# A change to a kernel

A Trainium2 kernel in raw Bass. Each change is traced through the code before it is run; then its result is given, and at the end why.

## The inputs

From the reference program:

~~~python
kernel_name = 'mk_decoder_postln_d2_seqx_r4_4818c7'
~~~

The reference program's inputs, by name, type and shape:

~~~text
x: float32 [32, 128, 256]
ctx_1024: float32 [32, 128, 256]
L0_attn_Wg: float32 [256, 256]
L0_attn_bg: float32 [256]
L0_attn_Wv: float32 [256, 256]
L0_attn_bv: float32 [256]
L0_attn_Wo: float32 [256, 256]
L0_attn_bo: float32 [256]
L0_xattn_Wq: float32 [256, 256]
L0_xattn_bq: float32 [256]
L0_xattn_Wk: float32 [256, 256]
L0_xattn_bk: float32 [256]
L0_xattn_Wv: float32 [256, 256]
L0_xattn_bv: float32 [256]
L0_xattn_Wo: float32 [256, 256]
L0_xattn_bo: float32 [256]
L0_ffn_w_int8: int32 [256, 256]
L0_ffn_weight_scale: float32 []
L0_ffn_bias: float32 [256]
L1_attn_ln_w: float32 [256]
L1_attn_ln_b: float32 [256]
L1_attn_v_w: float32 [512, 256]
L1_attn_v_b: float32 [512]
L1_attn_mx_w: float32 [1152, 256]
L1_attn_mx_b: float32 [1152]
L1_attn_h_w: float32 [256, 512]
L1_attn_h_b: float32 [256]
L1_attn_qk_gamma: float32 [2, 128]
L1_attn_qk_beta: float32 [2, 128]
L1_attn_ema_delta: float32 [256, 16, 1]
L1_attn_ema_alpha: float32 [256, 16, 1]
L1_attn_ema_beta: float32 [256, 16, 1]
L1_attn_ema_gamma: float32 [256, 16]
L1_attn_ema_omega: float32 [256]
L1_attn_rb_alpha: float32 [1, 128]
L1_attn_rb_beta: float32 [1, 128]
L1_xattn_Wq: float32 [1024, 256]
L1_xattn_bq: float32 [1024]
L1_xattn_Wk: float32 [1024, 256]
L1_xattn_bk: float32 [1024]
L1_xattn_Wv: float32 [1024, 256]
L1_xattn_bv: float32 [1024]
L1_xattn_Wo: float32 [256, 1024]
L1_xattn_bo: float32 [256]
L1_ffn_router_w: float32 [8, 256]
L1_ffn_w1: float32 [8, 256, 1024]
L1_ffn_w2: float32 [8, 1024, 256]
~~~

## The kernel

This version passes the check below. Parts that the changes do not touch are left out, as marked.

~~~python
import math
from contextlib import ExitStack
import numpy as np
import concourse.bass as bass
from concourse import mybir
F32 = mybir.dt.float32
BF16 = mybir.dt.bfloat16
I32 = mybir.dt.int32
U32 = mybir.dt.uint32
ALU = mybir.AluOpType
ACT = mybir.ActivationFunctionType
AX = mybir.AxisListType
P = 128
B, S, D = 32, 128, 256
TILES = B * S // P
H = 16
HALF = H // 2
HD = D // H
LN_EPS = 1e-5
def pipeline(eng, rounds, unroll, steps, depth=2):
# ... lines 21 to 35 left out
def item_done(eng, sem, n, inc=1):
    eng.wait_ge(sem, (n + 1) * inc)
def slot_free(eng, sem, n, depth, inc=1):
    if type(n) is int and n < depth:
        return
    eng.wait_ge(sem, (n + (1 - depth)) * inc)
class Kit:
    def __init__(self, nc, stack, name):
        self.nc, self.stack, self.name, self.sems = nc, stack, name, []
    def sb(self, name, shape, dt=F32):
        return self.stack.enter_context(self.nc.sbuf_tensor(f"{self.name}_{name}", shape, dt))
    def ps(self, name, shape, dt=F32):
        return self.stack.enter_context(self.nc.psum_tensor(f"{self.name}_{name}", shape, dt))
    def sem(self, name):
        handle = self.stack.enter_context(self.nc.semaphore(f"{self.name}_{name}"))
        self.sems.append(handle.num)
        return handle
# ... lines 53 to 58 left out
            def _(sp):
                for first, last in zip(firsts, lasts):
                    sp.sem_clear(range(first, last + 1))
def bcast(row, n=P):
    return row.partition_broadcast(n)
# ... lines 64 to 76 left out
        kit = Kit(nc, stack, "l0a")
# ... lines 78 to 81 left out
        ln = kit.sb("ln", [P, TILES, H])
# ... lines 83 to 87 left out
        kit = Kit(nc, stack, "l0ap")
        w = kit.sb("w", [P, 2, 2 * D])
        bias = kit.sb("bias", [P, 2 * D])
        x = kit.sb("x", [P, 2, D])
        xt = kit.sb("xt", [P, 2, D])
        sq = kit.sb("sq", [P, 2, D])
        inv = kit.sb("inv", [P, TILES, H])
        lo = kit.sb("lo", [P, TILES, H])
        ps_t = [kit.ps(f"ps_t{u}", [P, D]) for u in range(2)]
        ps_gv = [kit.ps(f"ps_gv{u}", [P, 2 * D]) for u in range(2)]
        w_loaded, b_loaded, made = kit.sem("w_loaded"), kit.sem("b_loaded"), kit.sem("ident_made")
        x_loaded = [kit.sem(f"x_loaded{u}") for u in range(2)]
# ... lines 100 to 105 left out
            def _(sp):
                sp.dma_start(w[:, :, :], wgv.rearrange("(k p) n -> p k n", p=P)).then_inc(w_loaded, 16)
                sp.dma_start(bias[:, :], bcast(bgv)).then_inc(b_loaded, 16)
                def load(k, u):
                    slot_free(sp, xt_ready, 2 * k + u, 2)
                    sp.dma_start(x[:, u, :], x_in[2 * k + u, :, :]).then_inc(x_loaded[u], 16)
                pipeline(sp, TILES // 2, 2, [(0, load)])
# ... lines 113 to 157 left out
                def sum_squares(k, u):
                    n = 2 * k + u
                    item_done(dve, squared, n)
                    dve.tensor_reduce(n2[:, n, :], sq[:, u, :].rearrange("p (h d) -> p h d", h=H),
                                      AX.X, ALU.add).then_inc(summed, 1)
# ... lines 163 to 180 left out
        kit = Kit(nc, stack, "l0ah")
# ... lines 182 to 199 left out
        st = kit.sb("st", [P, 2, 6, HALF])
# ... lines 201 to 364 left out
                def store(k, u):
                    item_done(sp, normalised, 2 * k + u)
                    sp.dma_start(att_out[k, :, u * P:(u + 1) * P], o[:, u, :, :].rearrange("p h d -> p (h d)")).then_inc(o_stored[u], 16)
# ... lines 368 to 373 left out
        self.stats = kit.sb("ln_stats", [P, 2, 6])
        self.mv = kit.sb("ln_mv", [P, 2, 2])
        self.ve = kit.sb("ln_ve", [P, 2, 1])
        self.rstd = kit.sb("ln_rstd", [P, 2, 1])
        self.half = kit.sb("ln_half", [P, 1])
        self.spare = kit.sb("ln_spare", [P, 1])
        self.eps = kit.sb("ln_eps", [P, 1])
        self.half_set = kit.sem("ln_half_set")
        self.stats_done, self.mv_done = kit.sem("ln_stats_done"), kit.sem("ln_mv_done")
        self.ve_done, self.rstd_done = kit.sem("ln_ve_done"), kit.sem("ln_rstd_done")
    def preset(self, pool):
        pool.memset(self.half[:, :], -0.5).then_inc(self.half_set, 1)
        pool.memset(self.eps[:, :], LN_EPS).then_inc(self.half_set, 1)
        pool.wait_ge(self.half_set, 2)
# ... lines 388 to 394 left out
    def root(self, pool, n, u, normed):
        item_done(pool, self.mv_done, n)
        pool.tensor_tensor(self.ve[:, u, :], self.mv[:, u, 1:2], self.eps[:, :], ALU.add).then_inc(self.ve_done, 1)
        item_done(pool, self.ve_done, n)
        slot_free(pool, normed, n, 2)
        pool.tensor_tensor(self.rstd[:, u, :], self.ve[:, u, :], self.half[:, :], ALU.pow).then_inc(self.rstd_done, 1)
    def apply(self, dve, out, r, n, u, normed):
        item_done(dve, self.rstd_done, n)
        dve.tensor_scalar(out, r, self.mv[:, u, 0:1], self.rstd[:, u, :], ALU.subtract, ALU.mult).then_inc(normed, 1)
def attention_output(nc, name, att, w, bo, x_in, x_out):
    feats = att.shape[2]
    chunks = feats // P
    with ExitStack() as stack:
        kit = Kit(nc, stack, name)
        ident = kit.sb("ident", [P, P])
        wo = kit.sb("wo", [P, chunks, D])
        bias = kit.sb("bias", [P, D])
        a = kit.sb("a", [P, 2, feats])
        at = kit.sb("at", [P, 2, feats])
        x = kit.sb("x", [P, 2, D])
        xb = kit.sb("xb", [P, 2, D])
        r = kit.sb("r", [P, 2, D])
        y = kit.sb("y", [P, 2, D])
        ps_t = [kit.ps(f"ps_t{u}", [P, feats]) for u in range(2)]
        ps_y = [kit.ps(f"ps_y{u}", [P, D]) for u in range(2)]
        w_loaded, b_loaded, made = kit.sem("w_loaded"), kit.sem("b_loaded"), kit.sem("ident_made")
        a_loaded = [kit.sem(f"a_loaded{u}") for u in range(2)]
        x_loaded = [kit.sem(f"x_loaded{u}") for u in range(2)]
        stored = [kit.sem(f"stored{u}") for u in range(2)]
        transposed, at_copied, projected = kit.sem("transposed"), kit.sem("at_copied"), kit.sem("projected")
        x_biased, residual_done, normed = kit.sem("x_biased"), kit.sem("residual_done"), kit.sem("normed")
        norm = NormSteps(kit)
        with nc.Block() as block:
# ... lines 428 to 431 left out
                def load(k, u):
                    n = 2 * k + u
                    slot_free(sp, transposed, n, 2)
                    sp.dma_start(a[:, u, :], att[n, :, :]).then_inc(a_loaded[u], 16)
                    slot_free(sp, x_biased, n, 2)
                    sp.dma_start(x[:, u, :], x_in[n, :, :]).then_inc(x_loaded[u], 16)
# ... lines 438 to 466 left out
                def store(k, u):
                    n = 2 * k + u
                    item_done(act, normed, n)
                    act.dma_start(x_out[n, :, :], y[:, u, :]).then_inc(stored[u], 16)
# ... lines 471 to 478 left out
                def bias_x(k, u):
                    n = 2 * k + u
                    item_done(pool, x_loaded[u], k, 16)
                    slot_free(pool, residual_done, n, 2)
                    pool.tensor_tensor(xb[:, u, :], x[:, u, :], bias[:, :], ALU.add).then_inc(x_biased, 1)
                def root(k, u):
                    norm.root(pool, 2 * k + u, u, normed)
                pipeline(pool, TILES // 2, 2, [(1, root), (0, bias_x)])
            @block.vector
            def _(dve):
# ... lines 489 to 496 left out
                def apply(k, u):
                    n = 2 * k + u
                    slot_free(dve, stored[u], k, 1, 16)
                    norm.apply(dve, y[:, u, :], r[:, u, :], n, u, normed)
                pipeline(dve, TILES // 2, 2, [(0, residual), (1, apply)])
        kit.clear_semaphores()
def l0_xattn(nc, x_in, ctx, wq, wk, wv, bq, bk, bv, att_out):
    with ExitStack() as stack:
        kit = Kit(nc, stack, "l0x")
        ident = kit.sb("ident", [P, P])
        identb = kit.sb("identb", [P, P], BF16)
# ... lines 508 to 520 left out
        st = kit.sb("st", [P, 2, 2, HALF])
        o = kit.sb("o", [P, 2, HALF, HD])
        ps_t = kit.ps("ps_t", [P, 4, P])
# ... lines 524 to 535 left out
        with nc.Block() as block:
# ... lines 537 to 547 left out
            def _(sp):
# ... lines 549 to 556 left out
                def load(k, b):
                    for c, src in enumerate((x_in, ctx)):
                        slot_free(sp, xct_ready, k, 2)
                        sp.dma_start(xc[:, b, c, :], src[k, :, :]).then_inc(xc_loaded[c][b], 16)
                def store(n, k, b, u):
                    item_done(sp, normalised, n)
                    sp.dma_start(att_out[k, :, u * P:(u + 1) * P],
                                 o[:, u, :, :].rearrange("p h d -> p (h d)")).then_inc(o_stored[u], 16)
# ... lines 565 to 568 left out
            def _(pe):
# ... lines 570 to 618 left out
                def apply(n, k, b, u):
# ... lines 620 to 632 left out
            def _(act):
# ... lines 634 to 637 left out
                def copy_xct(k, b):
                    item_done(act, xct_ready, k)
                    slot_free(act, v_projected, k, 2)
                    act.activation(xct[:, b, :, :].rearrange("p a n -> p (a n)"),
                                   ps_t[:, :, :].rearrange("p a n -> p (a n)"), ACT.Copy).then_inc(xct_copied, 1)
                def exponentials(n, k, b, u):
                    item_done(act, shifted, n)
                    slot_free(act, high_transposed, n, 2)
                    act.activation(e[:, u, :, :], sx[:, u, :, :], ACT.Exp, scale=HD ** -0.5).then_inc(exped, 1)
                def copy_et(n, k, b, u):
                    item_done(act, low_transposed, n)
                    slot_free(act, applied, n, 2)
                    act.activation(et[:, u, 0:4, :], ps_e[:, :, :], ACT.Copy).then_inc(et_low_copied, 1)
                pipeline(act, TILES // 2, 4, [(2, per_unit(copy_et)), (0, per_tile(copy_xct)), (1, per_unit(exponentials))])
            @block.vector
            def _(dve):
# ... lines 654 to 662 left out
                def add_kv(k, b):
# ... lines 664 to 666 left out
                    dve.tensor_tensor(va[:, b, :, 0:HD], ps_t[:, 0:2, :].rearrange("p a (h d) -> p (a h) d", d=HD),
                                      b_v[:, :].rearrange("p (h d) -> p h d", d=HD), ALU.add).then_inc(v_biased, 1)
                def shift(n, k, b, u):
                    item_done(dve, scored, n)
                    dve.tensor_reduce(st[:, u, 0, :], ps_s[:, :, 0:2, :], AX.X, ALU.max).then_inc(maxed, 1)
                    item_done(dve, maxed, n)
                    slot_free(dve, exped, n, 2)
                    dve.tensor_tensor(sx[:, u, :, :].rearrange("p (r g) j -> p r g j", g=2), ps_s[:, :, 0:2, :],
                                      st[:, u, 0, :].rearrange("p (r g) -> p r g", g=2).unsqueeze(3).to_broadcast([P, 4, 2, P]),
                                      ALU.subtract).then_inc(shifted, 1)
# ... lines 677 to 680 left out
                def normalise(n, k, b, u):
                    item_done(dve, applied, n)
                    po = ps_o[:, 0:HALF * (HD + 1)].rearrange("p (h d) -> p h d", d=HD + 1)
                    dve.reciprocal(st[:, u, 1, :], po[:, :, HD]).then_inc(rowsum_inv, 1)
                    item_done(dve, rowsum_inv, n)
                    slot_free(dve, o_stored[u], k, 1, 16)
                    dve.tensor_tensor(o[:, u, :, :], po[:, :, 0:HD], spread(st[:, u, 1, :], HD), ALU.mult).then_inc(normalised, 1)
# ... lines 688 to 695 stand in the diff
        identb = kit.sb("identb", [P, P], BF16)
# ... lines 697 to 905 stand in the diff
        kit = Kit(nc, stack, "mc")
        prm = kit.sb("prm", [P, 3, 2, NE])
        gm = kit.sb("gm", [P, 2, NE])
        om = kit.sb("om", [P, 2])
        pa = kit.sb("pa", [P, 2, 2, NE])
        q = kit.sb("q", [P, 3, 2, NE])
        cf = kit.sb("cf", [P, 2, 2, NE])
# ... lines 913 to 921 left out
        ps = [kit.ps(f"ps{i}", [P, 4, BM]) for i in range(2)]
        names = ("loaded", "x_loaded", "sig_done", "pa_done", "q_done", "log_done", "coef_done", "lag_set", "arg_done",
                 "exp_done", "prod_done", "k_done", "pad_zeroed", "pad_done", "pad_stored", "t_zeroed", "t_loaded",
                 "convolved", "activated", "stored")
        (loaded, x_loaded, sig_done, pa_done, q_done, log_done, coef_done, lag_set, arg_done,
         exp_done, prod_done, k_done, pad_zeroed, pad_done, pad_stored, t_zeroed, t_loaded,
         convolved, activated, stored) = (kit.sem(n) for n in names)
        with nc.Block() as block:
            @block.sync
            def _(sp):
# ... lines 932 to 935 left out
                for g in range(G):
                    sp.dma_start(xg[L * g:L * g + L, :, :], xn[:, :, CH * g:CH * g + CH]).then_inc(x_loaded, 16)
# ... lines 938 to 947 left out
                for g in range(G):
                    sp.dma_start(mx_out[:, :, CH * g:CH * g + CH], o[L * g:L * g + L, :, :]).then_inc(stored, 16)
                sp.wait_ge(stored, 16 * G)
            @block.gpsimd
            def _(pool):
                pool.iota(lag[:, :], pattern=[[1, L]], base=0, channel_multiplier=0,
                          allow_small_or_imprecise_dtypes=True).then_inc(lag_set, 1)
                pool.memset(kp[:, :, 0:L - 1], 0.0).then_inc(pad_zeroed, 1)
                pool.memset(t[:, :, :], 0.0).then_inc(t_zeroed, 1)
# ... lines 957 to 969 left out
            def _(dve):
# ... lines 971 to 980 left out
                for h in range(2):
                    ins = dve.tensor_tensor(arg[:, h, :, :], q[:, 2, h, :].unsqueeze(2).to_broadcast([P, NE, L]),
# ... lines 983 to 986 left out
                for h in range(2):
                    ins = dve.tensor_tensor(kr[:, h, :, :], ex[:, h, :, :],
# ... lines 989 to 1007 left out
def mega_attn(nc, x_in, xn_in, mx_in, m, x_out):
    G = 4
    NG, GP = TILES // G, G * P
    XT = 3
    with ExitStack() as stack:
        kit = Kit(nc, stack, "ma")
# ... lines 1014 to 1034 left out
        x2 = kit.sb("x2", [P, 2, G, D])
# ... lines 1036 to 1043 left out
        st = kit.sb("st", [P, 3, G])
# ... lines 1045 to 1047 left out
        stats = kit.sb("stats", [P, G, 6])
        mv = kit.sb("mv", [P, 2, G, 2])
        ve, rstd = kit.sb("ve", [P, G]), kit.sb("rstd", [P, 2, G])
        half, eps = kit.sb("half", [P, G]), kit.sb("eps", [P, G])
        ps_t = [kit.ps(f"ps_t{i}", [P, 4, P]) for i in range(2)]
# ... lines 1053 to 1068 left out
        xin_loaded = [[kit.sem(f"{c}_loaded{u}") for u in range(2)] for c in ("xn", "mx")]
        x_loaded = [kit.sem(f"x_loaded{u}") for u in range(3)]
        stored = [kit.sem(f"stored{u}") for u in range(2)]
# ... lines 1072 to 1074 left out
        rows = [(b_v, m["bv"]), (b_uh, m["buh"]), (b_h, m["bh"])]
        W_LOADS = 16 * (len(loads) + len(rows) + 5)
        with nc.Block() as block:
            @block.sync
            def _(sp):
                def load(g):
                    slot_free(sp, xt_ready, g, 2, 4)
                    for c, src in ((1, mx_in), (0, xn_in)):
                        for t in range(G):
                            sp.dma_start(xin[:, g % 2, c, t, :], tiles(src)[G * g + t, :, :, :]).then_inc(xin_loaded[c][g % 2], 16)
# ... lines 1085 to 1089 left out
                def store(g):
                    for t in range(G):
                        item_done(sp, normed, G * g + t)
                        sp.dma_start(tiles(x_out)[G * g + t, :, :, :], y[:, g % 2, t, :]).then_inc(stored[g % 2], 16)
# ... lines 1094 to 1122 left out
                def root(g):
                    item_done(pool, mv_done, g, G)
                    pool.tensor_tensor(ve[:, :], mv[:, g % 2, :, 1], eps[:, :], ALU.add).then_inc(ve_done, 1)
                    item_done(pool, ve_done, g)
                    slot_free(pool, normed, g, 2, G)
                    pool.tensor_tensor(rstd[:, g % 2, :], ve[:, :], half[:, :], ALU.pow).then_inc(rstd_done, 1)
# ... lines 1129 to 1409 left out
def l1_xattn(nc, x_in, ctx, w, att_out):
    W, QH = 64, 4
# ... lines 1412 to 1418 left out
        kit = Kit(nc, stack, "l1x")
# ... lines 1420 to 1431 left out
        st = kit.sb("st", [P, 2, 2, QH])
        o = kit.sb("o", [P, 2, QH, W])
        ps_t = kit.ps("ps_t", [P, 4, P])
# ... lines 1435 to 1450 left out
            def _(pool):
                identity_f32(nc, pool, ident, made)
# ... lines 1453 to 1459 left out
                def load(t, b):
                    for c, src in enumerate((x_in, ctx)):
                        slot_free(sp, xct_ready, t, 2)
                        sp.dma_start(xc[:, b, c, :], src[t, :, :]).then_inc(xc_loaded[c][b], 16)
                def store(n, t, b, j, s):
                    item_done(sp, normalised, n)
                    sp.dma_start(att_out[t, :, QF * j:QF * j + QF],
                                 o[:, s, :, :].rearrange("p h d -> p (h d)")).then_inc(o_stored[s], 16)
# ... lines 1468 to 1567 left out
EXPERTS, FFN, TOPK = 8, 1024, 2
# ... lines 1569 to 1572 left out
        kit = Kit(nc, stack, "moe")
# ... lines 1574 to 1579 left out
def moe_route(nc, x_in, router, acc, gate, slot, expert):
    N = TILES * EXPERTS
    with ExitStack() as stack:
        kit = Kit(nc, stack, "mr")
# ... lines 1584 to 1590 left out
        before = kit.sb("before", [P, EXPERTS, EXPERTS])
# ... lines 1592 to 1595 left out
        at = kit.sb("at", [P, GROUPS])
        cnt = kit.sb("cnt", [P, EXPERTS])
        grp = kit.sb("grp", [P, EXPERTS])
        sums = kit.sb("sums", [P, EXPERTS, EXPERTS])
# ... lines 1600 to 1613 left out
        ps_t = [kit.ps(f"ps_t{u}", [P, 2, P]) for u in range(2)]
# ... lines 1615 to 1621 left out
        LOAD = 4
        x_loaded = [kit.sem(f"x_loaded{i}") for i in range(TILES // LOAD)]
# ... lines 1624 to 1642 left out
            def _(sp):
                sp.dma_start(rw[:, :, :], router.rearrange("(k p) n -> p k n", p=P)).then_inc(w_loaded, 16)
                for i in range(TILES // LOAD):
                    sp.dma_start(acc[:, LOAD * i:LOAD * i + LOAD, :],
                                 x_in[LOAD * i:LOAD * i + LOAD, :, :].rearrange("t p d -> p t d")).then_inc(x_loaded[i], 16)
# ... lines 1648 to 1689 left out
                def then(ins):
                    ins.then_inc(step, 1)
                    count[0] += 1
                    dve.wait_ge(step, count[0])
# ... lines 1694 to 1749 left out
def moe_experts(nc, w12, acc, gate, slot, expert, xs, xs_zeroed, ys, x_out):
    FC, Q, WB, XB, HB, YB = FFN // P, GROUP // P, 6, 4, 4, 4
    W2 = 2 * FFN
    with ExitStack() as stack:
        kit = Kit(nc, stack, "me")
# ... lines 1755 to 1762 left out
        stats = kit.sb("stats", [P, TILES, 6])
        mv = kit.sb("mv", [P, TILES, 2])
        std = kit.sb("std", [P, TILES])
        rstd = kit.sb("rstd", [P, TILES])
        eps = kit.sb("eps", [P, 1])
        out = kit.sb("out", [P, YB, D])
        ps_t = [kit.ps(f"ps_t{i}", [P, 2, GROUP]) for i in range(2)]
        ps_h = [kit.ps(f"ps_h{i}", [P, 2, GROUP]) for i in range(HB)]
        ps_y = [kit.ps(f"ps_y{i}", [P, 2 * D]) for i in range(Q)]
# ... lines 1772 to 1775 left out
        w_loaded = [kit.sem(f"w_loaded{i}") for i in range(WB)]
# ... lines 1777 to 1779 left out
        stored = [kit.sem(f"stored{i}") for i in range(YB)]
        with nc.Block() as block:
# ... lines 1782 to 1800 left out
            def _(sp):
# ... lines 1802 to 1812 left out
                def store(t):
                    item_done(sp, normed, t)
                    sp.dma_start(x_out[t, :, :], out[:, t % YB, :]).then_inc(stored[t % YB], 16)
# ... lines 1816 to 1848 left out
            def _(act):
# ... lines 1850 to 1854 left out
                def store_y(j):
                    item_done(act, y_copied, j, Q)
                    act.dma_start(ys[GROUP * j:GROUP * j + GROUP, :].rearrange("(q p) d -> p q d", p=P),
                                  yo[:, j % 2, :, :]).then_inc(yo_stored[j % 2], 16)
                unrolled(GROUPS, [(0, gelu), (2, store_y)])
                act.wait_ge(eps_set, 1)
                def root(b):
                    at = slice(YB * b, YB * b + YB)
                    act.wait_ge(mv_done, YB * (b + 1))
                    act.activation(std[:, at], mv[:, at, 1], ACT.Sqrt, bias=eps[:, :]).then_inc(std_done, 1)
                unrolled(TILES // YB, [(0, root)])
            @block.vector
            def _(dve):
# ... lines 1868 to 1889 left out
                def invert(b):
                    at = slice(YB * b, YB * b + YB)
                    item_done(dve, std_done, b)
                    dve.reciprocal(rstd[:, at], std[:, at]).then_inc(rstd_done, 1)
                def apply(t):
# ... lines 1895 to 1898 left out
                    dve.tensor_scalar(out[:, t % YB, :], acc[:, t, :], mv[:, t, 0:1], rstd[:, t:t + 1],
                                      ALU.subtract, ALU.mult).then_inc(normed, 1)
                unrolled(TILES, [(0, combine), (YB + 2, apply)])
        kit.clear_semaphores()
def unrolled(count, steps):
    for s in range(count + max(lag for lag, _ in steps)):
        for lag, f in steps:
            if 0 <= s - lag < count:
                f(s - lag)
GROUP = 256
GROUPS = (TOPK * B * S - EXPERTS) // GROUP + EXPERTS
MAX_GROUPS = B * S // GROUP
SLOTS = GROUPS * GROUP
def zero_rows(nc, kit, xs):
    zero = kit.sb("zero", [P, D])
    zero_set, zeroed = kit.sem("zero_set"), kit.sem("zeroed")
    with nc.Block() as block:
        @block.vector
        def _(dve):
            dve.memset(zero[:, :], 0.0).then_inc(zero_set, 1)
        @block.sync
        def _(sp):
            sp.wait_ge(zero_set, 1)
            sp.dma_start(xs.rearrange("(p n) d -> p n d", p=P),
                         zero[:, :].unsqueeze(1).to_broadcast([P, SLOTS // P, D])).then_inc(zeroed, 16)
    return zeroed
def decoder(nc, t, out):
    with ExitStack() as stack:
        decoder_stages(nc, t, out, Kit(nc, stack, "dec"))
def decoder_stages(nc, t, out, kit):
    xs = nc.dram_tensor("xs", (SLOTS, D), F32, kind="Internal").ap()
    xs_zeroed = zero_rows(nc, kit, xs)
    x1, x2, x3, x4, x5 = (nc.dram_tensor(f"x{n}", (TILES, P, D), F32, kind="Internal").ap() for n in range(1, 6))
    att0 = nc.dram_tensor("att0", (TILES, P, D), F32, kind="Internal").ap()
    l0_attn(nc, t["x"], t["wgv"], t["bgv"], att0)
    attention_output(nc, "l0ao", att0, t["wo0"], t["bo0"], t["x"], x1)
# ... lines 1935 to 1944 stand in the diff
    l1_xattn(nc, x4, t["ctx"], {k[1:]: v for k, v in t.items() if k[0] == "y"}, att2)
    attention_output(nc, "l1xo", att2, t["ywo"], t["ybo"], x4, x5)
    l1_moe(nc, x5, t["router"], t["w12"], xs, xs_zeroed, out)
def kernel(**inputs):
    import concourse.bacc as bacc
    from concourse.bass_utils import run_bass_kernel_spmd
    def a(name):
# ... lines 1952 to 1956 left out
    arrays = {
# ... lines 1958 to 1964 left out
        "fw": a("L0_ffn_w_int8").T, "fs": a("L0_ffn_weight_scale").reshape(1), "fb": a("L0_ffn_bias"),
# ... lines 1966 to 1968 left out
    half = Z // 2
    angle = np.exp(np.arange(half) * (-math.log(10000.0) / half))[:, None] * np.arange(L)[None, :]
    rot = np.stack([np.concatenate([np.cos(angle)] * 2), np.concatenate([-np.sin(angle), np.sin(angle)])], axis=1)
    same = np.where(np.arange(P)[:, None] % BQ == np.arange(P)[None, :] % BQ, 0.0, -1e30)
    ab = np.stack([a("L1_attn_rb_alpha")[0], a("L1_attn_rb_beta")[0]])
    arrays |= {
        "mlnw": a("L1_attn_ln_w"), "mlnb": a("L1_attn_ln_b"),
# ... lines 1976 to 2001 left out
~~~

## The check

Each version is built for the chip and then run in the instruction-level simulator with its race detector on. The run must end, and the outputs must be finite and agree with the reference within bounds. A version can fail by a data race, a semaphore race, a deadlock, NaN or inf, wrong values, a read of memory that it has not written, or a refusal by the build. The simulator fills memory that was never written with NaN and refuses most reads of bytes that still belong to an earlier tile. The race detector takes semaphore waits and drains, with what follows from them, as order. Queue order serves between TensorE's matmuls and transposes, except in the row-tile case below; on another engine it does not order a compute instruction's write after an earlier compute instruction's read, whatever the distance. It also counts as data races, when nothing orders them, two engines on one PSUM bank and 32-partition quadrant, reads included; two matmuls from different row tiles of one tiling mode into one bank and quadrant; and two Pool instructions in which different Q7 cores both read or both write the same 16 partitions, the cores being counted from each operand's start partition. A wait on an engine's compute instruction covers its earlier compute instructions. Most reads of SBUF or PSUM bytes last written under another tensor's name are refused, padding included.

## Change 1, to the kernel above

~~~diff
--- before.py
+++ after.py
@@ -688,8 +688,10 @@
                 pipeline(dve, TILES // 2, 4, [(1, per_unit(shift)), (0, per_tile(add_q)), (2, per_unit(copy_et)), (0, per_tile(add_kv)),
                                               (3, per_unit(normalise))])
         kit.clear_semaphores()
-def l0_ffn(nc, x_in, w_int, w_scale, bias_row, x_out):
+def l0_ffn(nc, x_in, w_int, w_scale, bias_row, ln_w, ln_b, x_out, xn_out):
     magic = 1.5 * 2.0 ** 23
+    G = 4
+    NG = TILES // G
     with ExitStack() as stack:
         kit = Kit(nc, stack, "ffn")
         ident = kit.sb("ident", [P, P])
@@ -697,209 +699,244 @@
         w_i = kit.sb("w_i", [P, 2, D], I32)
         w = kit.sb("w", [P, 2, D], BF16)
         ws = kit.sb("ws", [P, 1])
-        wsd = kit.sb("wsd", [P, 1])
+        wsd = kit.sb("wsd", [P, G])
         bias = kit.sb("bias", [P, D])
-        x = kit.sb("x", [P, 2, D])
-        xb = kit.sb("xb", [P, 2, D])
+        lnw, lnb = kit.sb("lnw", [P, D]), kit.sb("lnb", [P, D])
+        x = kit.sb("x", [P, 3, G, D])
+        xb = kit.sb("xb", [P, 2, G, D])
         sq = kit.sb("sq", [P, D])
-        st = kit.sb("st", [P, 2, 8])
-        half = kit.sb("half", [P, 1])
-        xs = kit.sb("xs", [P, 2, D])
-        xq = kit.sb("xq", [P, 2, D], BF16)
-        xqt = kit.sb("xqt", [P, 2, D], BF16)
-        r = kit.sb("r", [P, 2, D])
-        y = kit.sb("y", [P, 2, D])
-        ps_t = [kit.ps(f"ps_t{u}", [P, D], BF16) for u in range(2)]
-        ps_y = [kit.ps(f"ps_y{u}", [P, D]) for u in range(2)]
-        names = ("made", "made_b", "w_loaded", "w_ready", "wsd_ready", "half_set", "x_biased", "squares_summed", "maxed",
-                 "ms_done", "rms_done", "top_done", "top_inv", "scale_done", "yscale_done", "scaled", "quantised",
-                 "transposed", "xqt_copied", "multiplied", "residual_done", "normed")
-        (made, made_b, w_loaded, w_ready, wsd_ready, half_set, x_biased, squares_summed, maxed,
-         ms_done, rms_done, top_done, top_inv, scale_done, yscale_done, scaled, quantised,
-         transposed, xqt_copied, multiplied, residual_done, normed) = (kit.sem(n) for n in names)
-        x_loaded = [kit.sem(f"x_loaded{u}") for u in range(2)]
-        stored = [kit.sem(f"stored{u}") for u in range(2)]
-        norm = NormSteps(kit)
+        sums = kit.sb("sums", [P, 2, G])
+        st = kit.sb("st", [P, 2, 7, G])
+        neg, half = kit.sb("neg", [P, G]), kit.sb("half", [P, G])
+        eps = kit.sb("eps", [P, G])
+        xs = kit.sb("xs", [P, G, D])
+        xq = kit.sb("xq", [P, G, D], BF16)
+        xqt = kit.sb("xqt", [P, 2, G, P], BF16)
+        r = kit.sb("r", [P, 2, G, D])
+        stats = kit.sb("stats", [P, G, 6])
+        mv = kit.sb("mv", [P, 2, G, 2])
+        ln = kit.sb("ln", [P, 2, 8, G])
+        y, xh, xw, xn = (kit.sb(n, [P, 2, G, D]) for n in ("y", "xh", "xw", "xn"))
+        ps_t = [kit.ps(f"ps_t{u}", [P, 2, G, P], BF16) for u in range(2)]
+        ps_y = [[kit.ps(f"ps_y{u}{j}", [P, 2, D]) for j in range(2)] for u in range(2)]
+        names = ("made", "made_b", "w_loaded", "w_ready", "wsd_ready", "set", "x_biased", "squares_summed", "maxed",
+                 "ms_done", "rms_done", "top_done", "top_inv", "rate_done", "scale_done", "yscale_done", "scaled", "quantised",
+                 "transposed", "xqt_copied", "multiplied", "residual_done", "stats_done", "mv_done", "ln_step", "ln_done",
+                 "normed", "renormed", "weighted", "shifted")
+        (made, made_b, w_loaded, w_ready, wsd_ready, set_, x_biased, squares_summed, maxed,
+         ms_done, rms_done, top_done, top_inv, rate_done, scale_done, yscale_done, scaled, quantised,
+         transposed, xqt_copied, multiplied, residual_done, stats_done, mv_done, ln_step, ln_done,
+         normed, renormed, weighted, shifted) = (kit.sem(n) for n in names)
+        x_loaded = [kit.sem(f"x_loaded{u}") for u in range(3)]
+        y_stored = [kit.sem(f"y_stored{u}") for u in range(2)]
+        xn_stored = [kit.sem(f"xn_stored{u}") for u in range(2)]
+        def rows(a, g):
+            return a[G * g:G * g + G, :, :].rearrange("t p d -> p t d")
+        def over_group(row):
+            return row.unsqueeze(1).to_broadcast([P, G, D])
         with nc.Block() as block:
             @block.sync
             def _(sp):
+                def load(g):
+                    slot_free(sp, x_biased, g, 3)
+                    slot_free(sp, maxed, g, 3)
+                    slot_free(sp, scaled, g, 3, G)
+                    slot_free(sp, squares_summed, g, 3, G)
+                    sp.dma_start(x[:, g % 3, :, :], rows(x_in, g)).then_inc(x_loaded[g % 3], 16)
+                def store_y(g):
+                    item_done(sp, normed, g, G)
+                    sp.dma_start(rows(x_out, g), y[:, g % 2, :, :]).then_inc(y_stored[g % 2], 16)
+                def store_xn(g):
+                    item_done(sp, shifted, g)
+                    sp.dma_start(rows(xn_out, g), xn[:, g % 2, :, :]).then_inc(xn_stored[g % 2], 16)
+                load(0)
                 sp.dma_start(w_i[:, :, :], w_int.rearrange("(k p) n -> p k n", p=P)).then_inc(w_loaded, 16)
                 sp.dma_start(ws[:, :], bcast(w_scale)).then_inc(w_loaded, 16)
                 sp.dma_start(bias[:, :], bcast(bias_row)).then_inc(w_loaded, 16)
-                def load(k, u):
-                    n = 2 * k + u
-                    slot_free(sp, x_biased, n, 2)
-                    slot_free(sp, squares_summed, n, 2)
-                    slot_free(sp, scaled, n, 2)
-                    sp.dma_start(x[:, u, :], x_in[n, :, :]).then_inc(x_loaded[u], 16)
-                pipeline(sp, TILES // 2, 2, [(0, load)])
+                sp.dma_start(lnw[:, :], bcast(ln_w)).then_inc(w_loaded, 16)
+                sp.dma_start(lnb[:, :], bcast(ln_b)).then_inc(w_loaded, 16)
+                for s in range(1, NG + 3):
+                    if s < NG:
+                        load(s)
+                    if 0 <= s - 2 < NG:
+                        store_y(s - 2)
+                    if 0 <= s - 3 < NG:
+                        store_xn(s - 3)
+                for u in range(2):
+                    sp.wait_ge(y_stored[u], 16 * NG // 2)
+                    sp.wait_ge(xn_stored[u], 16 * NG // 2)
             @block.gpsimd
             def _(pool):
                 identity_f32(nc, pool, ident, made)
-                norm.preset(pool)
-                pool.memset(half[:, :], -0.5).then_inc(half_set, 1)
-                pool.wait_ge(half_set, 1)
-                pool.wait_ge(w_loaded, 3 * 16)
-                def rms(k, u):
-                    n = 2 * k + u
-                    item_done(pool, ms_done, n)
-                    slot_free(pool, scale_done, n, 2)
-                    pool.tensor_tensor(st[:, u, 3:4], st[:, u, 2:3], half[:, :], ALU.pow).then_inc(rms_done, 1)
-                def bias_x(k, u):
-                    n = 2 * k + u
-                    item_done(pool, x_loaded[u], k, 16)
-                    slot_free(pool, residual_done, n, 2)
-                    pool.tensor_tensor(xb[:, u, :], x[:, u, :], bias[:, :], ALU.add).then_inc(x_biased, 1)
-                def root(k, u):
-                    norm.root(pool, 2 * k + u, u, normed)
-                pipeline(pool, TILES // 2, 2, [(0, rms), (0, bias_x), (1, root)])
+                pool.memset(half[:, :], -0.5).then_inc(set_, 1)
+                pool.memset(neg[:, :], -1.0).then_inc(set_, 1)
+                pool.memset(eps[:, :], LN_EPS).then_inc(set_, 1)
+                pool.wait_ge(set_, 3)
+                pool.wait_ge(w_loaded, 5 * 16)
+                def rms(g):
+                    item_done(pool, ms_done, g)
+                    pool.tensor_tensor(st[:, g % 2, 1, :], st[:, g % 2, 0, :], half[:, :], ALU.pow).then_inc(rms_done, 1)
+                def bias_x(g):
+                    item_done(pool, x_loaded[g % 3], g // 3, 16)
+                    slot_free(pool, residual_done, g, 2, G)
+                    pool.tensor_tensor(xb[:, g % 2, :, :], x[:, g % 3, :, :], over_group(bias[:, :]), ALU.add).then_inc(x_biased, 1)
+                count = [0]
+                def then(ins):
+                    ins.then_inc(ln_step, 1)
+                    count[0] += 1
+                    pool.wait_ge(ln_step, count[0])
+                def roots(g):
+                    item_done(pool, mv_done, g, G)
+                    slot_free(pool, normed, g, 2, G)
+                    slot_free(pool, renormed, g, 2, G)
+                    mean, var = mv[:, g % 2, :, 0], mv[:, g % 2, :, 1]
+                    at = [ln[:, g % 2, i, :] for i in range(8)]
+                    then(pool.tensor_tensor(at[2], var, eps[:, :], ALU.add))
+                    then(pool.tensor_tensor(at[0], at[2], half[:, :], ALU.pow))
+                    pool.tensor_tensor(at[3], mean, at[0], ALU.mult).then_inc(ln_step, 1)
+                    pool.tensor_tensor(at[4], var, at[0], ALU.mult).then_inc(ln_step, 1)
+                    count[0] += 2
+                    pool.wait_ge(ln_step, count[0])
+                    pool.tensor_tensor(at[1], at[3], neg[:, :], ALU.mult).then_inc(ln_done, 1)
+                    then(pool.tensor_tensor(at[5], at[4], at[0], ALU.mult))
+                    then(pool.tensor_tensor(at[6], at[5], eps[:, :], ALU.add))
+                    then(pool.tensor_tensor(at[2], at[6], half[:, :], ALU.pow))
+                    pool.tensor_tensor(at[7], at[2], at[0], ALU.mult).then_inc(ln_done, 1)
+                def affine(g):
+                    item_done(pool, renormed, g, G)
+                    slot_free(pool, shifted, g, 2)
+                    pool.tensor_tensor(xw[:, g % 2, :, :], xh[:, g % 2, :, :], over_group(lnw[:, :]), ALU.mult).then_inc(weighted, 1)
+                    item_done(pool, weighted, g)
+                    slot_free(pool, xn_stored[g % 2], g // 2, 1, 16)
+                    pool.tensor_tensor(xn[:, g % 2, :, :], xw[:, g % 2, :, :], over_group(lnb[:, :]), ALU.add).then_inc(shifted, 1)
+                for s in range(NG + 2):
+                    if s < NG:
+                        rms(s)
+                        bias_x(s)
+                    if 0 <= s - 1 < NG:
+                        roots(s - 1)
+                    if 0 <= s - 2 < NG:
+                        affine(s - 2)
             @block.scalar
             def _(act):
                 act.wait_ge(made, 2)
                 act.activation(identb[:, :], ident[:, :], ACT.Copy).then_inc(made_b, 1)
-                act.wait_ge(w_loaded, 3 * 16)
+                def sum_squares(g):
+                    item_done(act, x_loaded[g % 3], g // 3, 16)
+                    slot_free(act, ms_done, g, 2)
+                    for t in range(G):
+                        slot_free(act, squares_summed, G * g + t, 1)
+                        act.activation(sq[:, :], x[:, g % 3, t, :], ACT.Square, accum_out=sums[:, g % 2, t:t + 1]).then_inc(squares_summed, 1)
+                def copy_xqt(g):
+                    item_done(act, transposed, g)
+                    slot_free(act, multiplied, g, 1, 2)
+                    act.activation(xqt[:, :, :, :], ps_t[g % 2][:, :, :, :], ACT.Copy).then_inc(xqt_copied, 1)
+                def apply(g):
+                    act.wait_ge(ln_done, 2 * g + 1)
+                    slot_free(act, y_stored[g % 2], g // 2, 1, 16)
+                    for t in range(G):
+                        act.activation(y[:, g % 2, t, :], r[:, g % 2, t, :], ACT.Identity, scale=ln[:, g % 2, 0, t:t + 1],
+                                       bias=ln[:, g % 2, 1, t:t + 1]).then_inc(normed, 1)
+                sum_squares(0)
+                act.wait_ge(w_loaded, 5 * 16)
                 act.activation(w[:, :, :], w_i[:, :, :], ACT.Copy).then_inc(w_ready, 1)
-                def sum_squares(k, u):
-                    n = 2 * k + u
-                    item_done(act, x_loaded[u], k, 16)
-                    slot_free(act, squares_summed, n, 1)
-                    slot_free(act, ms_done, n, 2)
-                    act.activation(sq[:, :], x[:, u, :], ACT.Square, accum_out=st[:, u, 0:1]).then_inc(squares_summed, 1)
-                def copy_xqt(k, u):
-                    n = 2 * k + u
-                    item_done(act, transposed, n)
-                    slot_free(act, multiplied, n, 2)
-                    act.activation(xqt[:, u, :], ps_t[u][:, :], ACT.Copy).then_inc(xqt_copied, 1)
-                def store(k, u):
-                    n = 2 * k + u
-                    item_done(act, normed, n)
-                    act.dma_start(x_out[n, :, :], y[:, u, :]).then_inc(stored[u], 16)
-                pipeline(act, TILES // 2, 2, [(0, sum_squares), (1, copy_xqt), (3, store)])
-                for u in range(2):
-                    act.wait_ge(stored[u], 16 * TILES // 2)
+                for s in range(1, NG + 2):
+                    if s < NG:
+                        sum_squares(s)
+                    if 0 <= s - 1 < NG:
+                        copy_xqt(s - 1)
+                    if 0 <= s - 2 < NG:
+                        apply(s - 2)
             @block.tensor
             def _(pe):
                 pe.wait_ge(made_b, 1)
                 pe.wait_ge(w_ready, 1)
-                def transposes(k, u):
-                    n = 2 * k + u
-                    item_done(pe, quantised, n)
-                    slot_free(pe, xqt_copied, n, 2)
-                    for c in range(2):
-                        last = pe.transpose(ps_t[u][:, c * P:(c + 1) * P], xq[:, u, c * P:(c + 1) * P], identb[:, :])
+                def transposes(g):
+                    item_done(pe, quantised, g)
+                    slot_free(pe, xqt_copied, g, 2)
+                    for t in range(G):
+                        for c in range(2):
+                            last = pe.transpose(ps_t[g % 2][:, c, t, :], xq[:, t, c * P:(c + 1) * P], identb[:, :])
                     last.then_inc(transposed, 1)
-                def multiply(k, u):
-                    n = 2 * k + u
-                    item_done(pe, xqt_copied, n)
-                    slot_free(pe, residual_done, n, 2)
-                    for c in range(2):
-                        last = pe.matmul(ps_y[u][:, :], xqt[:, u, c * P:(c + 1) * P], w[:, c, :], start=c == 0, stop=c == 1)
-                    last.then_inc(multiplied, 1)
-                pipeline(pe, TILES // 2, 2, [(0, transposes), (1, multiply)])
+                def multiply(g):
+                    item_done(pe, xqt_copied, g)
+                    slot_free(pe, residual_done, g, 2, G)
+                    for t in range(G):
+                        for c in range(2):
+                            last = pe.matmul(ps_y[g % 2][t // 2][:, t % 2, :], xqt[:, c, t, :], w[:, c, :], start=c == 0, stop=c == 1)
+                        if t % 2:
+                            last.then_inc(multiplied, 1)
+                for s in range(NG):
+                    transposes(s)
+                    multiply(s)
             @block.vector
             def _(dve):
-                dve.wait_ge(w_loaded, 3 * 16)
-                dve.tensor_scalar(wsd[:, :], ws[:, :], 1.0 / 127.0, None, ALU.mult).then_inc(wsd_ready, 1)
+                def statistics(g):
+                    item_done(dve, x_loaded[g % 3], g // 3, 16)
+                    dve.tensor_reduce(sums_max(g), x[:, g % 3, :, :], AX.X, ALU.max, apply_absolute_value=True).then_inc(maxed, 1)
+                    item_done(dve, squares_summed, g, G)
+                    dve.tensor_scalar(st[:, g % 2, 0, :], sums[:, g % 2, :], 1.0 / D, 1e-6, ALU.mult, ALU.add).then_inc(ms_done, 1)
+                def sums_max(g):
+                    return st[:, g % 2, 2, :]
+                def quantise(g):
+                    item_done(dve, rms_done, g)
+                    item_done(dve, maxed, g)
+                    dve.tensor_tensor(st[:, g % 2, 3, :], sums_max(g), st[:, g % 2, 1, :], ALU.mult).then_inc(rate_done, 1)
+                    dve.wait_ge(rate_done, 2 * g + 1)
+                    dve.tensor_scalar(st[:, g % 2, 3, :], st[:, g % 2, 3, :], 1e-5, None, ALU.max).then_inc(top_done, 1)
+                    item_done(dve, top_done, g)
+                    dve.reciprocal(st[:, g % 2, 4, :], st[:, g % 2, 3, :]).then_inc(top_inv, 1)
+                    dve.tensor_tensor(st[:, g % 2, 6, :], st[:, g % 2, 3, :], wsd[:, :], ALU.mult).then_inc(yscale_done, 1)
+                    item_done(dve, top_inv, g)
+                    dve.tensor_tensor(st[:, g % 2, 5, :], st[:, g % 2, 4, :], st[:, g % 2, 1, :], ALU.mult).then_inc(rate_done, 1)
+                    dve.wait_ge(rate_done, 2 * g + 2)
+                    dve.tensor_scalar(st[:, g % 2, 5, :], st[:, g % 2, 5, :], 127.0, None, ALU.mult).then_inc(scale_done, 1)
+                    item_done(dve, scale_done, g)
+                    slot_free(dve, quantised, g, 1)
+                    for t in range(G):
+                        dve.tensor_scalar(xs[:, t, :], x[:, g % 3, t, :], st[:, g % 2, 5, t:t + 1], magic, ALU.mult, ALU.add).then_inc(scaled, 1)
+                    item_done(dve, scaled, g, G)
+                    slot_free(dve, transposed, g, 1)
+                    dve.tensor_scalar(xq[:, :, :], xs[:, :, :], magic, 127.0, ALU.subtract, ALU.min).then_inc(quantised, 1)
+                def residual(g):
+                    item_done(dve, x_biased, g)
+                    slot_free(dve, normed, g, 2, G)
+                    slot_free(dve, renormed, g, 2, G)
+                    item_done(dve, yscale_done, g)
+                    for t in range(G):
+                        item_done(dve, multiplied, 2 * g + t // 2)
+                        dve.scalar_tensor_tensor(out=r[:, g % 2, t, :], in0=ps_y[g % 2][t // 2][:, t % 2, :],
+                                                 scalar=st[:, g % 2, 6, t:t + 1], in1=xb[:, g % 2, t, :],
+                                                 op0=ALU.mult, op1=ALU.add).then_inc(residual_done, 1)
+                    for t in range(G):
+                        item_done(dve, residual_done, G * g + t)
+                        slot_free(dve, mv_done, G * g + t, G)
+                        dve.bn_stats(stats[:, t, :], r[:, g % 2, t, :]).then_inc(stats_done, 1)
+                    for t in range(G):
+                        item_done(dve, stats_done, G * g + t)
+                        slot_free(dve, ln_done, g, 2, 2)
+                        dve.bn_aggr(mv[:, g % 2, t, :], stats[:, t, :]).then_inc(mv_done, 1)
+                def renorm(g):
+                    dve.wait_ge(ln_done, 2 * g + 2)
+                    slot_free(dve, weighted, g, 2)
+                    for t in range(G):
+                        dve.tensor_scalar(xh[:, g % 2, t, :], r[:, g % 2, t, :], mv[:, g % 2, t, 0:1], ln[:, g % 2, 7, t:t + 1],
+                                          ALU.subtract, ALU.mult).then_inc(renormed, 1)
+                dve.wait_ge(w_loaded, 5 * 16)
+                dve.tensor_scalar(wsd[:, :], ws[:, :].to_broadcast([P, G]), 1.0 / 127.0, None, ALU.mult).then_inc(wsd_ready, 1)
                 dve.wait_ge(wsd_ready, 1)
-                def statistics(k, u):
-                    n = 2 * k + u
-                    item_done(dve, squares_summed, n)
-                    dve.tensor_reduce(st[:, u, 1:2], x[:, u, :], AX.X, ALU.max, apply_absolute_value=True).then_inc(maxed, 1)
-                    slot_free(dve, rms_done, n, 2)
-                    dve.tensor_scalar(st[:, u, 2:3], st[:, u, 0:1], 1.0 / D, 1e-6, ALU.mult, ALU.add).then_inc(ms_done, 1)
-                def quantise(k, u):
-                    n = 2 * k + u
-                    item_done(dve, rms_done, n)
-                    item_done(dve, maxed, n)
-                    dve.tensor_scalar(st[:, u, 4:5], st[:, u, 1:2], st[:, u, 3:4], 1e-5, ALU.mult, ALU.max).then_inc(top_done, 1)
-                    item_done(dve, top_done, n)
-                    dve.reciprocal(st[:, u, 5:6], st[:, u, 4:5]).then_inc(top_inv, 1)
-                    item_done(dve, top_inv, n)
-                    dve.tensor_scalar(st[:, u, 6:7], st[:, u, 5:6], st[:, u, 3:4], 127.0, ALU.mult, ALU.mult).then_inc(scale_done, 1)
-                    slot_free(dve, residual_done, n, 2)
-                    dve.tensor_tensor(st[:, u, 7:8], st[:, u, 4:5], wsd[:, :], ALU.mult).then_inc(yscale_done, 1)
-                    item_done(dve, scale_done, n)
-                    slot_free(dve, quantised, n, 2)
-                    dve.tensor_scalar(xs[:, u, :], x[:, u, :], st[:, u, 6:7], magic, ALU.mult, ALU.add).then_inc(scaled, 1)
-                    item_done(dve, scaled, n)
-                    slot_free(dve, transposed, n, 2)
-                    dve.tensor_scalar(xq[:, u, :], xs[:, u, :], magic, 127.0, ALU.subtract, ALU.min).then_inc(quantised, 1)
-                def residual(k, u):
-                    n = 2 * k + u
-                    item_done(dve, multiplied, n)
-                    item_done(dve, x_biased, n)
-                    item_done(dve, yscale_done, n)
-                    slot_free(dve, normed, n, 2)
-                    dve.scalar_tensor_tensor(out=r[:, u, :], in0=ps_y[u][:, :], scalar=st[:, u, 7:8], in1=xb[:, u, :],
-                                             op0=ALU.mult, op1=ALU.add).then_inc(residual_done, 1)
-                    item_done(dve, residual_done, n)
-                    norm.statistics(dve, r[:, u, :], n, u, normed)
-                def apply(k, u):
-                    n = 2 * k + u
-                    slot_free(dve, stored[u], k, 1, 16)
-                    norm.apply(dve, y[:, u, :], r[:, u, :], n, u, normed)
-                pipeline(dve, TILES // 2, 2, [(0, statistics), (2, residual), (0, quantise), (3, apply)])
+                for s in range(NG + 2):
+                    if s < NG:
+                        statistics(s)
+                    if 0 <= s - 1 < NG:
+                        residual(s - 1)
+                    if s < NG:
+                        quantise(s)
+                    if 0 <= s - 2 < NG:
+                        renorm(s - 2)
         kit.clear_semaphores()
 L, BM, Z, HV, NE = B, S, 128, 512, 16
 BQ = P // L
-def mega_norm(nc, x_in, ln_w, ln_b, xn_out):
-    with ExitStack() as stack:
-        kit = Kit(nc, stack, "mn")
-        wb = kit.sb("wb", [P, 2, D])
-        x = kit.sb("x", [P, 2, D])
-        xh = kit.sb("xh", [P, 2, D])
-        xw = kit.sb("xw", [P, 2, D])
-        y = kit.sb("y", [P, 2, D])
-        wb_loaded, normed, scaled, shifted = (kit.sem(n) for n in ("wb_loaded", "normed", "scaled", "shifted"))
-        x_loaded = [kit.sem(f"x_loaded{u}") for u in range(2)]
-        stored = [kit.sem(f"stored{u}") for u in range(2)]
-        norm = NormSteps(kit)
-        with nc.Block() as block:
-            @block.sync
-            def _(sp):
-                sp.dma_start(wb[:, 0, :], bcast(ln_w)).then_inc(wb_loaded, 16)
-                sp.dma_start(wb[:, 1, :], bcast(ln_b)).then_inc(wb_loaded, 16)
-                def load(k, u):
-                    n = 2 * k + u
-                    slot_free(sp, normed, n, 2)
-                    sp.dma_start(x[:, u, :], x_in[n, :, :]).then_inc(x_loaded[u], 16)
-                pipeline(sp, TILES // 2, 2, [(0, load)])
-            @block.vector
-            def _(dve):
-                def statistics(k, u):
-                    n = 2 * k + u
-                    item_done(dve, x_loaded[u], k, 16)
-                    norm.statistics(dve, x[:, u, :], n, u, normed)
-                def apply(k, u):
-                    n = 2 * k + u
-                    slot_free(dve, scaled, n, 2)
-                    norm.apply(dve, xh[:, u, :], x[:, u, :], n, u, normed)
-                pipeline(dve, TILES // 2, 2, [(0, statistics), (1, apply)])
-            @block.gpsimd
-            def _(pool):
-                norm.preset(pool)
-                pool.wait_ge(wb_loaded, 32)
-                def root(k, u):
-                    norm.root(pool, 2 * k + u, u, normed)
-                def affine(k, u):
-                    n = 2 * k + u
-                    item_done(pool, normed, n)
-                    slot_free(pool, shifted, n, 2)
-                    pool.tensor_tensor(xw[:, u, :], xh[:, u, :], wb[:, 0, :], ALU.mult).then_inc(scaled, 1)
-                    item_done(pool, scaled, n)
-                    slot_free(pool, stored[u], k, 1, 16)
-                    pool.tensor_tensor(y[:, u, :], xw[:, u, :], wb[:, 1, :], ALU.add).then_inc(shifted, 1)
-                pipeline(pool, TILES // 2, 2, [(0, root), (1, affine)])
-            @block.scalar
-            def _(act):
-                def store(k, u):
-                    n = 2 * k + u
-                    item_done(act, shifted, n)
-                    act.dma_start(xn_out[n, :, :], y[:, u, :]).then_inc(stored[u], 16)
-                pipeline(act, TILES // 2, 2, [(1, store)])
-                for u in range(2):
-                    act.wait_ge(stored[u], 16 * TILES // 2)
-        kit.clear_semaphores()
 def mega_conv(nc, xn, ema, gamma, omega, toep, mx_out):
     G, CH = 4, D // 4
     with ExitStack() as stack:
@@ -1935,10 +1972,9 @@
     att1 = nc.dram_tensor("att1", (TILES, P, D), F32, kind="Internal").ap()
     l0_xattn(nc, x1, t["ctx"], t["xwq"], t["xwk"], t["xwv"], t["xbq"], t["xbk"], t["xbv"], att1)
     attention_output(nc, "l0xo", att1, t["xwo"], t["xbo"], x1, x2)
-    l0_ffn(nc, x2, t["fw"], t["fs"], t["fb"], x3)
     xn, mx = (nc.dram_tensor(n, (L, BM, D), F32, kind="Internal").ap() for n in ("xn", "mx"))
     toep = nc.dram_tensor("toep", (L, D, L), F32, kind="Internal").ap()
-    mega_norm(nc, x3, t["mlnw"], t["mlnb"], xn)
+    l0_ffn(nc, x2, t["fw"], t["fs"], t["fb"], t["mlnw"], t["mlnb"], x3, xn)
     mega_conv(nc, xn, t["ema"], t["emag"], t["emao"], toep, mx)
     mega_attn(nc, x3, xn, mx, {k[1:]: v for k, v in t.items() if k[0] == "m"}, x4)
     att2 = nc.dram_tensor("att2", (TILES, P, 4 * D), F32, kind="Internal").ap()
~~~

### Trace

**Step 1, the hunks.**
- Signature: `ln_w, ln_b, xn_out` are added, with `G = 4`, `NG = 8`.
- Buffers: `x` gets 3 slots of 4 tiles. `xb`, `r`, `y`, `xh`, `xw`, `xn` get 2. `xs`, `xq` get one. `xqt` is one buffer of [2, G, P]. `st` becomes [2, 7, G], and `ln`, `mv`, `stats`, `sums` are new.
- PSUM: `ps_t` is 2 × [2, 4, 128] BF16, `ps_y` is 2 × 2 × [2, 256] F32.
- Semaphores: 30 named, plus 3 `x_loaded`, 2 `y_stored`, 2 `xn_stored`.
- SP, Pool, ACT, PE and DVE programs are rewritten per group.
- `mega_norm` is removed; `decoder_stages` passes `mlnw`, `mlnb`, `x3`, `xn`.

**Step 2, space and banks.** `ps_t[u]` is 2·4·128·2 = 2048 bytes, one bank. Each `ps_y[u][j]` is 2·256·4 = 2048 bytes, one bank. That is 6 of 8 banks, each tensor filling its own. SBUF: `x` 12288 bytes, seven buffers of 8192 (`xb`, `r`, `y`, `xh`, `xw`, `xn`, with `w_i`, `xs` and the rest under one more), far below the limit. The 37 semaphores also fit.

**Step 3, the x slots.** `load(3)` rewrites slot 0. Readers of group 0 are `bias_x`, the max reduce, four `xs` instructions and four Squares. The waits are `x_biased` ≥ 1, `maxed` ≥ 1, `scaled` ≥ (3-2)·4 = 4, `squares_summed` ≥ 4. All four readers are covered. Could a consumer's wait for `x_loaded[0]` ≥ 16 be met by load 3? Each consumer has passed it before load 3 is issued, so no. `load(7)` waits 5, 5, 20, 20, which is group 4, the previous holder of slot 1.

**Step 4, sums and squares.** ACT's `sum_squares(2)` waits `ms_done` ≥ 1, so DVE has read `sums[0]`. `sq` is rewritten only after `squares_summed` ≥ n. DVE waits 4(g+1) before reading. All four columns are then written.

**Step 5, the st rows.** Row 1 is written by Pool in `rms(g)`. Its reader two groups back is `quantise(g-2)`; `ms_done` of g comes from a DVE instruction after it, and a wait on that covers earlier ones. The slot waits on `rms_done` and `scale_done` that were dropped are thus replaced. Row 0 is rewritten by `statistics(g)` after DVE waited `rms_done` in `quantise(g-2)`. `rate_done` rises by two per group: waits 2g+1 and 2g+2 follow exactly one increment each (g = 0: 1, 2; g = 7: 15, 16). Row 3's in-place max is preceded by the first wait, and `reciprocal` and the row 6 product follow `top_done`. Row 6 was last read by `residual(g-2)`, whose `residual_done` waits passed at iteration g-1. Row 5's scalar readers are covered by `scaled`. No unordered pair remains.

**Step 6, xs, xq, transposes.** `xs` is single: `quantised` ≥ g precedes its rewrite. `xq` is single: `transposed` ≥ g precedes its rewrite. PE `transposes(2)` waits `xqt_copied` ≥ 1, freeing `ps_t[0]`. Eight 128-column BF16 blocks fill the bank at 256-byte steps. Per the Trainium skill (PSUM page) such transposes clear the bank's bits but never accumulate and place aligned even runs correctly, so packing is safe. ACT copies after the eighth.

**Step 7, xqt and the product.** `copy_xqt(g)` waits `multiplied` ≥ 2g, which is all of group g-1, so one `xqt` buffer suffices. `multiply(g)` waits `xqt_copied` ≥ g+1 and `residual_done` ≥ 4(g-1). In one bank, does the t = 1 `start` spoil t = 0? The t = 0 group has already stopped; the skill's PSUM page says `first_mm` clears bits and not data. Disjoint columns, so the first result stands. DVE reads t = 0 after `multiplied` ≥ 2g+1, when PE has finished bank j = 0 and may be writing only j = 1. A collision is ruled out.

**Step 8, residual and statistics.** `residual(2)` rewrites `r[0]` after `normed` ≥ 4 and `renormed` ≥ 4, both readers that come after `bn_stats`. `stats[t]` waits `mv_done` ≥ 4g+t-3, its last reader. `mv[g%2]` waits `ln_done` ≥ 2(g-1), Pool's reads done; DVE's own reads are covered by `renormed`. `xb` readers are covered by `residual_done` in `bias_x`.

**Step 9, roots.** `at[2]` = var+eps, `at[0]` = rstd, `at[3]`, `at[4]` after a wait, then `count` +2 and a wait. `at[1]` = -mean·rstd gives `ln_done` 2g+1. `at[5]`, `at[6]`, the second `at[2]` each pass through `then`. `at[7]` gives 2g+2. Can the second increment arrive before the first? The `ln_step` waits between them order them. ACT's 2g+1 therefore means `at[1]`, with `at[0]` earlier. `at[7]` has no direct Pool wait, yet its read of `at[2]` precedes group g+2's write: Pool waits `renormed`, which DVE raises only after `ln_done` 2g+2. Closed. Each `ln_step` per group is 6, counted 6.

**Step 10, arithmetic.** y = r·rstd - mean·rstd. Its mean is about 0 and its variance var·rstd², so `at[7]` = rstd·(var·rstd²+eps)^-0.5 and `xh` = (r-mean)·`at[7]` equal the removed second norm up to rounding. `xw`, `xn` apply `lnw`, `lnb`. L = 32 and BM = 128, so `xn` is (32, 128, 256), matching `rows(xn_out, g)`. The quantisation order of operations is unchanged.

**Step 11, output slots.** `xh` waits `weighted` ≥ g-1, `xw` waits `shifted` ≥ g-1, `xn` waits `xn_stored`, `y` waits `y_stored[g%2]` ≥ 16·(g//2). Final waits are 64 each for four stores. The removed `mega_norm` end waits are replaced by these.

**Step 12, does the order run?** SP at s = 2 issues `load(2)` then waits `normed` ≥ 4. ACT reaches `apply(0)` after `sum_squares(2)` and `copy_xqt(1)`, needing `quantise(1)`, all from loads 0 to 2. SP at s = 3 issues `load(3)`, then needs `apply(1)`, reached after `sum_squares(3)`, already loaded. `store_xn(0)` needs `affine(0)`, Pool s = 2, after DVE's `renorm(0)` at s = 2, which needs only `rms(2)` and `transposed` ≥ 2. DVE `residual(2)` at s = 3 needs `apply(0)`. ACT, ending at s = 9, reaches `apply(7)`; Pool's s = 9 does `affine(7)`; SP's s = 10 does `store_xn(7)`. No cycle appears.

**Step 13, operands.** Residual has one PSUM input. Pool touches SBUF only. `wsd` reads `ws` widened to [P, G] after 80 on `w_loaded`. ACT's Identity takes [P, 1] scale and bias, which the skill's ScalarE page allows. All SBUF operands start at partition 0.

**Step 14, weighing.** Nothing found fails. The riskiest access is DVE reading `ps_y[g%2][0]` while PE continues the group; `item_done(dve, multiplied, 2 * g + t // 2)` with separate banks closes it. The remaining doubt is builder treatment of the widened `ws` and of Identity. A pass is expected.

Verdict before the run: it passes the check (chance of passing: 87 in 100).

### Result

The version passed the check.

## Why change 1 passed

A near version failed with a data race:

~~~text
RaceCondition: Single-core race (core 0)
WRITE(ffn_r) without proper synchronization with prior op READ(ffn_r) which is DVE instruction #1924, but this WRITE is only synchronized with DVE instructions through #1923.
[cut]
~~~

From that version to this one:

~~~diff
--- before.py
+++ after.py
@@ -902,4 +902,5 @@
                     item_done(dve, x_biased, g)
                     slot_free(dve, normed, g, 2, G)
+                    slot_free(dve, renormed, g, 2, G)
                     item_done(dve, yscale_done, g)
                     for t in range(G):
~~~

The easiest place to break is the reuse of `r`, which has two group slots and two late readers: `apply` on ACT and `renorm` on DVE. `residual(g)` rewrites slot `g % 2` after `renorm(g-2)` read it. Both run on DVE, but queue order does not order a write after an earlier read. That rule comes from the check's description.

`slot_free(dve, normed, g, 2, G)` covers only ACT. `slot_free(dve, renormed, g, 2, G)` waits for 4(g-1), all four `renorm` reads of group g-2.

The near version lacks exactly that line. Its message names a WRITE of `ffn_r` against the READ in DVE instruction #1924, ordered only through #1923. In the loop, `quantise(g)` stands directly before `renorm(g-2)`. Without the line, `residual(g)` still waits `multiplied`, which follows `quantised` through PE and ACT and so covers DVE up to the end of `quantise(g)`. Likely #1923 is that `xq` instruction and #1924 the first `renorm` read; the message does not name the pair by line. Pool's `x_biased` for g is raised before `affine(g-2)`, so it gives no cover.

Whether the short version would give wrong values on a chip was not run.

The trace in hindsight. The forecast was right. Step 8 decided it: `residual(2)` rewrites `r[0]` after `normed` ≥ 4 and `renormed` ≥ 4, "both readers".

Step 2 is false: "seven buffers of 8192" names six, and "the rest under one more" is wrong, since `w_i`, `w`, `xs`, `xq`, `xqt`, `sq`, `bias`, `lnw` and `lnb` alone take 15360 bytes. Space stays ample.

Step 9 is false: "Each `ln_step` per group is 6, counted 6". It is 7: two, two, then three, matched by `count`.

Step 12 is false: "needs only rms(2) and transposed ≥ 2". `renorm(0)` also waits `ln_done` ≥ 2, from `roots(0)`.

The pass settles the builder doubts over the widened `ws` and Identity.

To carry over. When fusing stages gives a double-buffered tile a second, later reader, check that its next writer waits for each reader, including one on the writer's own Vector queue.
